# A change to a kernel

A Trainium2 kernel in raw Bass. Each change is traced through the code before it is run; then its result is given, and at the end why.

## The kernel

This version passes the check below. Parts that the changes do not touch are left out, as marked.

~~~python
from contextlib import ExitStack
import concourse.bass as bass
from concourse import mybir
P = 128
# ... lines 5 to 10 stand in the diff
RMAX = bass.bass_isa.ReduceOp.max
MAGIC = 12582912.0
BIG = 3.0e38
HEADS, TOP_K_RATIO = 4, 0.3
LN_EPS, RMS_EPS, Q_EPS = 1e-5, 1e-6, 1e-5
def build(nc, x, ctx_h, Wq, Wk, gamma_raw, w_gate, w_up, w_down, out):
    B, N, D = x.shape
    DM = ctx_h.shape[2]
    F = w_gate.shape[0]
    NT = N // P
    KD = D // P
    NU = F // 512
    KF = F // P
    TILES = B * NT
    GROUP = 2048
    K_TOP = max(1, int(N * TOP_K_RATIO))
    SIM_SCALE = 1.0 / (float(DM // HEADS) ** 0.5 * HEADS)
# ... lines 28 to 33 stand in the diff
        def sb(name, shape, dt=F32):
            return stack.enter_context(nc.sbuf_tensor(name, shape, dt))
        def ps(name, shape, dt=F32):
            return stack.enter_context(nc.psum_tensor(name, shape, dt))
        def sem(name):
            return stack.enter_context(nc.semaphore(name))
        X = sb("X", [P, B, NT, D])
        C = sb("C", [P, B, NT, DM])
        WgT = sb("WgT", [P, F // P, KD, P], BF16)
        WuT = sb("WuT", [P, F // P, KD, P], BF16)
        WdT = sb("WdT", [P, KF, D], BF16)
        identf = sb("identf", [P, P])
        onesf = sb("onesf", [P, P])
        wqk = sb("wqk", [P, 2, DM])
        M = sb("M", [P, DM])
        iota8 = sb("iota8", [P, 8])
        halfc = sb("halfc", [P, 8])
        gam = sb("gam", [P, 8])
        wsum = sb("wsum", [P, 3, 4])
        wm = sb("wm", [P, 3])
        ws = sb("ws", [P, 3])
        S0 = sb("S0", [P, 4 * GROUP])
        S1 = sb("S1", [P, 4 * GROUP])
        wq_b = sb("wq_b", [P, 2, GROUP], BF16)
# ... lines 58 to 74 stand in the diff
        mvx = sb("mvx", [P, NT, 2])
# ... lines 76 to 92 stand in the diff
        hsc = sb("hsc", [P, 8])
        qh = sb("qh", [P, 4])
        dh = sb("dh", [P, 4])
        G = [ps(f"G{k}", [P, 512]) for k in range(2)]
        U = [ps(f"U{k}", [P, 512]) for k in range(2)]
        DN = ps("DN", [P, 512])
# ... lines 99 to 104 stand in the diff
        s_xin = [sem(f"s_xin{k}") for k in range(B)]
        s_win = [[sem(f"s_win{w}_{g}") for g in range(4)] for w in range(3)]
        s_const = sem("s_const")
# ... lines 108 to 114 stand in the diff
        s_msb = sem("s_msb")
# ... lines 116 to 118 left out
        hT_ready = sem("hT_ready")
        gt_psum = sem("gt_psum")
        GT_ready = sem("GT_ready")
        sim_psum = sem("sim_psum")
        sim_ready = sem("sim_ready")
# ... lines 124 to 131 stand in the diff
        miss_ready = sem("miss_ready")
# ... lines 133 to 136 left out
        x1_ready = sem("x1_ready")
# ... lines 138 to 143 stand in the diff
        xqT_ready = [sem(f"xqT_ready{k}") for k in range(NT)]
        g_psum = sem("g_psum")
        u_psum = sem("u_psum")
        silu_done = sem("silu_done")
        mul_done = sem("mul_done")
        ssh_ready = sem("ssh_ready")
        amh_ready = sem("amh_ready")
        hcoef = sem("hcoef")
# ... lines 152 to 155 left out
        final_done = sem("final_done")
# ... lines 157 to 162 stand in the diff
            sp.dma_start(wqk[:, 0, :], Wq).then_inc(s_small, 16)
            sp.dma_start(wqk[:, 1, :], Wk).then_inc(s_small, 16)
            sp.dma_start(gam[:, 0:1], gamma_raw.to_broadcast([P, 1])).then_inc(s_small, 16)
            sp.dma_start(X[:, 0], x[0].rearrange("(t p) d -> p t d", p=P)).then_inc(s_xin[0], 16)
            for w, src in ((0, w_gate), (1, w_up)):
                for g in range(4):
                    sp.dma_start(STAGE[w][:, g * GROUP:(g + 1) * GROUP].rearrange("p (c d) -> p c d", d=D),
                                 src[g * 512:(g + 1) * 512, :].rearrange("(c p) d -> p c d", p=P)
                                 ).then_inc(s_win[w][g], 16)
            for k in range(1, B):
                sp.dma_start(X[:, k], x[k].rearrange("(t p) d -> p t d", p=P)).then_inc(s_xin[k], 16)
            n = 0
            for w, dst in ((0, WgT), (1, WuT), (2, None)):
                for g in range(4):
                    sp.wait_ge(s_wq, n + 1)
                    if n >= 1:
                        sp.wait_ge(s_wtg[(n - 1) % 2], 16 * ((n - 1) // 2 + 1))
                    if w < 2:
                        o = dst[:, 4 * g:4 * g + 4].rearrange("p c k m -> p (c k) m")
                    else:
                        o = WdT[:, :, g * P:(g + 1) * P]
                    sp.dma_start_transpose(o, wq_b[:, n % 2, :]).then_inc(s_wtg[n % 2], 16)
                    if w == 0:
                        sp.dma_start(S0[:, g * GROUP:(g + 1) * GROUP],
                                     w_down[g * P:(g + 1) * P, :]).then_inc(s_win[2][g], 16)
                    n += 1
            def xq(a):
                for j in range(NT):
                    sp.wait_ge(qx_ready, NT * a + j + 1)
                    if a:
                        sp.wait_ge(u_psum, NU * (NT * (a - 1) + j + 1))
                    sp.dma_start_transpose(xqT[:, j], qx[:, j, :]).then_inc(xqT_ready[j], 16)
            def store(i):
                sp.wait_ge(final_done, i + 1)
                b, t = divmod(i, NT)
                sp.dma_start(out[b, t * P:(t + 1) * P, :], X[:, b, t, :]).then_inc(s_out, 16)
            xq(0)
            for i in range(TILES):
                if i % NT == NT - 1 and i + 1 < TILES:
                    xq(i // NT + 1)
                sp.wait_ge(hq_ready, i + 1)
# ... lines 204 to 208 left out
            store(TILES - 2)
            store(TILES - 1)
            sp.wait_ge(s_out, 16 * TILES)
        @block.tensor
        def _(pe):
            def pre(a):
                if a:
                    pe.wait_ge(sim_ready, NT * a)
                for j in range(NT):
                    last = nc.tensor.transpose(AT[:, j * P:(j + 1) * P], C[:, a, j, :], identf[:, :])
# ... lines 219 to 253 stand in the diff
                u = NU * i + n
                if n == 0:
                    pe.wait_ge(xqT_ready[t], 16 * (b + 1))
                if u >= 2:
                    pe.wait_ge(silu_done, u - 1)
                for k in range(KD):
                    last = nc.tensor.matmul(G[u % 2][:, :], xqT[:, t, k, :], WgT[:, 4 * n:4 * n + 4, k, :],
                                            start=(k == 0), stop=(k == KD - 1))
                last.then_inc(g_psum, 1)
                if u >= 2:
                    pe.wait_ge(mul_done, u - 1)
# ... lines 265 to 267 left out
                last.then_inc(u_psum, 1)
            def down(i):
# ... lines 270 to 272 left out
                for k in range(KF):
                    last = nc.tensor.matmul(DN[:, :], hqT[:, i % 2, k, :], WdT[:, k, :],
                                            start=(k == 0), stop=(k == KF - 1))
                last.then_inc(down_psum, 1)
            pe.wait_ge(s_small, 48)
            pe.wait_ge(s_const, 5)
            nc.tensor.matmul(TR[:, 0:DM], wqk[:, 0, :], wqk[:, 1, :], start=True, stop=True).then_inc(s_m, 1)
            pe.wait_ge(s_ctx, 16)
# ... lines 281 to 307 stand in the diff
        def _(act):
# ... lines 309 to 364 stand in the diff
                act.wait_ge(g_psum, u + 1)
                if n == 0:
                    act.wait_ge(xcoef, b + 1)
                if u >= 2:
                    act.wait_ge(mul_done, u - 1)
                A(sg[:, u % 2, :], G[u % 2][:, :], ACT.Silu, scale=gsc[:, b % 2, t:t + 1]).then_inc(silu_done, 1)
            def squares(i, half):
                act.wait_ge(mul_done, NU * i + 2 * half + 2)
                if i >= 4 and half == 0:
                    act.wait_ge(hcoef, i - 3)
                A(junk_a[:, 2 * (i % 2) + half, :], h[:, i % 2, half * 1024:(half + 1) * 1024], ACT.Square,
                  accum_out=ssh[:, i % 4, half:half + 1]).then_inc(ssh_ready, 1)
            def scale_h(i):
                act.wait_ge(hcoef, i + 1)
                if i:
# ... lines 380 to 397 stand in the diff
            A(M[:, :], TR[:, 0:DM], ACT.Copy, scale=SIM_SCALE).then_inc(s_msb, 1)
            evac_hT(0)
            evac_GT(0)
# ... lines 401 to 423 stand in the diff
                        squares(i - 1, 1)
                    if n == 2:
# ... lines 426 to 433 stand in the diff
        def _(dve):
            V = nc.vector
            def sim_stats(a, js):
                for j in js:
                    dve.wait_ge(sim_ready, NT * a + j + 1)
                    V.bn_stats(bns[:, j, :], sim[:, j, :])
                dve.drain()
                for j in js:
                    last = V.bn_aggr(mvs[:, j, :], bns[:, j, :])
                last.then_inc(simstat, 1)
            def x_stats(a, js):
                if js[0] == 0:
                    dve.wait_ge(s_xin[a], 16)
                for j in js:
                    V.bn_stats(bnx[:, j, :], X[:, a, j, :])
                dve.drain()
# ... lines 450 to 472 stand in the diff
                V.tensor_reduce(miss[:, 0:1], idx, AX.X, ALU.max, apply_absolute_value=True)
                dve.drain()
                V.tensor_scalar(miss[:, 1:2], miss[:, 0:1], 4.0, None, ALU.is_gt).then_inc(miss_ready, 1)
            def threshold(a):
                V.tensor_scalar(idx, c_fin, -1.0, float(K_TOP - 1), ALU.mult, ALU.add)
                dve.drain()
                V.tensor_scalar(idx, idx, 0.0, 7.0, ALU.max, ALU.min)
# ... lines 480 to 486 left out
            def masked(a):
                for j in range(NT):
                    dve.wait_ge(sig_ready, NT * a + j + 1)
                    V.scalar_tensor_tensor(sig[:, j, :], sim[:, j, :], thr[:, j:j + 1], sig[:, j, :],
                                           ALU.is_ge, ALU.mult).then_inc(a_ready, 1)
            def x1(a):
# ... lines 493 to 534 stand in the diff
                lo, hi, mid, c, up, dl, dr = (brk[:, k:k + 1] for k in range(7))
                with dve.If(missed != 0):
                    for j in range(NT):
                        V.tensor_reduce(lo, sim[:, j, :], AX.X, ALU.min)
                        V.tensor_reduce(hi, sim[:, j, :], AX.X, ALU.max)
                        V.tensor_reduce(dl, sim[:, j, :], AX.X, ALU.max, apply_absolute_value=True)
# ... lines 541 to 545 left out
                        with dve.Fori(0, BISECTIONS):
                            V.tensor_scalar(dl, lo, 0.5, None, ALU.mult)
                            dve.drain()
                            V.scalar_tensor_tensor(mid, hi, 0.5, dl, ALU.mult, ALU.add)
                            dve.drain()
                            V.tensor_scalar(mask[:, :], sim[:, j, :], mid, None, ALU.is_ge, ALU.add, accum_out=c)
                            dve.drain()
                            V.tensor_scalar(up, c, float(K_TOP), None, ALU.is_ge)
                            V.tensor_scalar(dr, c, float(K_TOP), None, ALU.is_lt)
                            dve.drain()
# ... lines 556 to 562 stand in the diff
                dve.wait_ge(silu_done, u + 1)
# ... lines 564 to 577 stand in the diff
                dve.wait_ge(down_psum, i + 1)
                dve.wait_ge(hcoef, i + 1)
                V.scalar_tensor_tensor(X[:, b, t, :], DN[:, :], dh[:, i % 4:i % 4 + 1], X[:, b, t, :],
                                       ALU.mult, ALU.add).then_inc(final_done, 1)
            def w_scale(w):
                dve.wait_ge(s_wtot, w + 1)
                V.tensor_reduce(wm[:, w:w + 1], DN[:, 0:4], AX.X, ALU.add)
                dve.drain()
# ... lines 586 to 595 stand in the diff
                                    ALU.add, ALU.min)
                    dve.drain()
# ... lines 598 to 626 stand in the diff
        def _(pool):
            G_ = nc.gpsimd
            rsq, root, recip = halfc[:, 0:1], halfc[:, 1:2], halfc[:, 2:3]
            def bc(col, n):
                return col.to_broadcast([P, n])
            G_.memset(identf[:, :], 0.0)
# ... lines 633 to 644 left out
            def sigmoids(a, js):
                for j in js:
                    pool.wait_ge(sim_ready, NT * a + j + 1)
                    G_.tensor_scalar(sig[:, j, :], sig[:, j, :], gam[:, 2:3], gam[:, 2:3],
                                     ALU.mult, ALU.add).then_inc(sig_ready, 1)
            def first_threshold(a):
                pool.wait_ge(simstat, 2 * a + 2)
# ... lines 652 to 670 stand in the diff
                    G_.tensor_scalar(thr_t, nthr, -1.0, 0.0, ALU.mult, ALU.add).then_inc(thr_dve, 1)
            def ln_coef(a):
                pool.wait_ge(xstat, 2 * a + 2)
                G_.tensor_scalar(lnc[:, 3, :], mvx[:, :, 1], LN_EPS, 1.0, ALU.add, ALU.mult)
                pool.drain()
                G_.tensor_tensor(lnc[:, 0, :], lnc[:, 3, :], bc(rsq, NT), ALU.pow)
                pool.drain()
                G_.tensor_scalar(lnc[:, 3, :], lnc[:, 0, :], gam[:, 3:4], 0.0, ALU.mult, ALU.add)
                pool.drain()
# ... lines 680 to 689 stand in the diff
                for j in range(NT):
# ... lines 691 to 809 stand in the diff
# ... lines 810 to 828 left out
~~~

## The check

Each version is built for the chip and then run in the instruction-level simulator with its race detector on. The run must end, and the outputs must be finite and agree with the reference within bounds. A version can fail by a data race, a semaphore race, a deadlock, NaN or inf, wrong values, a read of memory that it has not written, or a refusal by the build. The simulator fills memory that was never written with NaN and refuses most reads of bytes that still belong to an earlier tile.

## Change 1, to the kernel above

~~~diff
--- before.py
+++ after.py
@@ -5,6 +5,7 @@
 F32 = mybir.dt.float32
 BF16 = mybir.dt.bfloat16
 I32 = mybir.dt.int32
+I8 = mybir.dt.int8
 ALU = mybir.AluOpType
 ACT = mybir.ActivationFunctionType
 AX = mybir.AxisListType
@@ -28,6 +29,7 @@
     AIM = K_TOP - 4.5
     START_Z = 0.525
     STEPS = (1 / 170, 1 / 250, 1 / 250, 1 / 500)
+    LEAD = 4
     BISECTIONS = 300
     assert NT == 4 and DM == P and NU == 4 and N == D == 512
     with ExitStack() as stack:
@@ -58,17 +60,19 @@
         S0b = S0[:, :].bitcast(BF16)
         hq = S0b[:, 0:2 * F].rearrange("p (a f) -> p a f", a=2)
         hqT = S0b[:, 2 * F:4 * F].rearrange("p (a k m) -> p a k m", a=2, k=KF)
-        sg = S0[:, 2 * F:2 * F + 1024].rearrange("p (a f) -> p a f", a=2)
-        junk_a = S0b[:, 4 * F + 2048:6 * F + 2048].rearrange("p (a f) -> p a f", a=4)
+        junk_w = WdT[:, :, :].rearrange("p k d -> p (k d)").rearrange("p (g f) -> p g f", g=4)
         h = S1[:, 0:2 * F].rearrange("p (a f) -> p a f", a=2)
         yh = S1[:, 2 * F:3 * F]
-        hT = sb("hT", [P, 2, N])
-        GT = sb("GT", [P, 2, N])
+        sg = S1[:, 3 * F:3 * F + 1024].rearrange("p (a f) -> p a f", a=2)
+        junk_a = S1[:, 3 * F + 1024:4 * F].bitcast(I8).rearrange("p (a f) -> p a f", a=4)
+        hT = sb("hT", [P, N])
+        GT = sb("GT", [P, N])
         sim = sb("sim", [P, NT, N])
+        xc = sb("xc", [P, NT, N])
         sig = sb("sig", [P, NT, N])
         mask = sb("mask", [P, N])
         below = sb("below", [P, N])
-        junk_s = sb("junk_s", [P, NT, N], BF16)
+        junk_s = sb("junk_s", [P, NT, N], I8)
         qx = sb("qx", [P, NT, D], BF16)
         xqT = sb("xqT", [P, NT, KD, P], BF16)
         bnx = sb("bnx", [P, NT, 6])
@@ -76,17 +80,18 @@
         bns = sb("bns", [P, NT, 6])
         mvs = sb("mvs", [P, NT, 2])
         lnc = sb("lnc", [P, 4, NT])
-        srch = sb("srch", [P, 12, NT])
-        sd, nthr, thr_t, sdg2, sdg3, cs, cnt, step_t, c_fin, idx, thr, ptmp = (srch[:, k, :] for k in range(12))
+        srch = sb("srch", [P, 8, NT])
+        sd, nthr, thr_t, cs, c_fin, idx, thr, ptmp = (srch[:, k, :] for k in range(8))
         m8 = sb("m8", [P, NT, 8])
         pick = sb("pick", [P, NT, 8])
         miss = sb("miss", [P, 2])
         flag = sb("flag", [P, 2])
         brk = sb("brk", [P, 8])
         xs = sb("xs", [P, 12, NT])
-        sumx, nmean, ssx, amx, rs, rr, inv_x, t0_x, t1_x, qsx, xs_u1, xs_u2 = (xs[:, k, :] for k in range(12))
+        sumx, nmean, ssx, amx, var_x, rr, m_x, dx, inv_x, qsx, su_x = (xs[:, k, :] for k in range(11))
         gsc = sb("gsc", [P, 2, NT])
         usc = sb("usc", [P, 2, NT])
+        su2 = sb("su2", [P, 2, NT])
         ssh = sb("ssh", [P, 4, 2])
         am4 = sb("am4", [P, 4, NU])
         amh = sb("amh", [P, 4])
@@ -99,6 +104,7 @@
         AT = ps("AT", [P, 512])
         SIM = ps("SIM", [P, 512])
         TR = ps("TR", [P, 512])
+        TRB = [TR, SIM]
         SB = [SIM, AT]
         s_small = sem("s_small")
         s_ctx = sem("s_ctx")
@@ -108,7 +114,9 @@
         s_wabs = sem("s_wabs")
         s_wtot = sem("s_wtot")
         s_wscale = sem("s_wscale")
-        s_wy = sem("s_wy")
+        s_wy_act = sem("s_wy_act")
+        s_wy_pool = sem("s_wy_pool")
+        dve_step = sem("dve_step")
         s_wq = sem("s_wq")
         s_wtg = [sem(f"s_wtg{k}") for k in range(2)]
         s_m = sem("s_m")
@@ -124,8 +132,6 @@
         sig_ready = sem("sig_ready")
         xstat = sem("xstat")
         simstat = sem("simstat")
-        lncoef = sem("lncoef")
-        lnx_ready = sem("lnx_ready")
         thr_act = sem("thr_act")
         thr_dve = sem("thr_dve")
         cnt_act = sem("cnt_act")
@@ -138,6 +144,8 @@
         xc_ready = sem("xc_ready")
         ssx_ready = sem("ssx_ready")
         amx_ready = sem("amx_ready")
+        rr_ready = sem("rr_ready")
+        qsx_ready = sem("qsx_ready")
         xcoef = sem("xcoef")
         yx_ready = sem("yx_ready")
         qx_ready = sem("qx_ready")
@@ -157,6 +165,11 @@
         s_out = sem("s_out")
         STAGE = [S0, S1, S0]
         block = stack.enter_context(nc.Block())
+        def attention_slot(attn, slot):
+            for a in range(1, B):
+                k = slot + LEAD - NU * NT * (a - 1)
+                if LEAD <= k < NU * NT + LEAD or (a > 1 and 0 <= k < LEAD):
+                    attn(a, k)
         @block.sync
         def _(sp):
             sp.dma_start(C[:, :, :, :], ctx_h.rearrange("b (t p) d -> p b t d", p=P)).then_inc(s_ctx, 16)
@@ -219,35 +232,36 @@
                 last.then_inc(ctxT_psum, 1)
             def pre_g(a):
                 pe.wait_ge(hT_ready, a + 1)
-                nc.tensor.matmul(AT[:, :], M[:, :], hT[:, a % 2, :], start=True, stop=True).then_inc(gt_psum, 1)
+                nc.tensor.matmul(AT[:, :], M[:, :], hT[:, :], start=True, stop=True).then_inc(gt_psum, 1)
             def sims(a, js):
                 for j in js:
                     if j == js[0]:
                         pe.wait_ge(GT_ready, a + 1)
                     if j >= 2:
                         pe.wait_ge(sim_ready, NT * a + j - 1)
-                    elif a:
-                        pe.wait_ge(sim_ready, NT * a)
-                    nc.tensor.matmul(SB[j % 2][:, :], GT[:, a % 2, j * P:(j + 1) * P], hT[:, a % 2, :],
+                    elif a and j == 0:
+                        pe.wait_ge(x1_ready, NT * a)
+                    nc.tensor.matmul(SB[j % 2][:, :], GT[:, j * P:(j + 1) * P], hT[:, :],
                                      start=True, stop=True).then_inc(sim_psum, 1)
             def a_transposes(a):
                 pe.wait_ge(a_ready, NT * a + NT)
                 for j in range(NT):
-                    if NT * a + j:
-                        pe.wait_ge(x1_ready, NT * a + j)
+                    if NT * a + j >= 2:
+                        pe.wait_ge(x1_ready, NT * a + j - 1)
                     for s in range(NT):
-                        last = nc.tensor.transpose(TR[:, s * P:(s + 1) * P], sig[:, s, j * P:(j + 1) * P], identf[:, :])
+                        last = nc.tensor.transpose(TRB[j % 2][:, s * P:(s + 1) * P], sig[:, s, j * P:(j + 1) * P],
+                                                   identf[:, :])
                     last.then_inc(aT_psum, 1)
-            def attn(a, s):
-                if s == 0:
+            def attn(a, k):
+                if k == 0:
                     sims(a, (0, 1))
-                if s == 1:
+                elif k == 1:
                     sims(a, (2, 3))
-                if s == 8 and a + 1 < B:
+                elif k == 8 and a + 1 < B:
                     pre(a + 1)
-                if s == 9 and a + 1 < B:
+                elif k == 10 and a + 1 < B:
                     pre_g(a + 1)
-                if s == 14:
+                elif k == 15:
                     a_transposes(a)
             def gate_up(i, n):
                 b, t = divmod(i, NT)
@@ -281,27 +295,32 @@
             pre(0)
             pe.wait_ge(s_msb, 1)
             pre_g(0)
-            sims(0, (0, 1))
-            sims(0, (2, 3))
-            for w in range(3):
-                if w == 2:
-                    for s in range(2, 14):
-                        attn(0, s)
+            attn(0, 0)
+            attn(0, 1)
+            def w_total(w):
                 pe.wait_ge(s_wabs, 4 * (w + 1))
                 if w:
                     pe.wait_ge(s_wscale, w)
                 nc.tensor.matmul(DN[:, 0:4], onesf[:, :], wsum[:, w, :], start=True, stop=True).then_inc(s_wtot, 1)
-            attn(0, 14)
-            pe.wait_ge(s_wtg[0], 16 * 6)
-            pe.wait_ge(s_wtg[1], 16 * 6)
+            w_total(0)
+            w_total(1)
+            attn(0, 8)
+            attn(0, 10)
+            attn(0, 15)
+            attn(1, 0)
+            attn(1, 1)
+            w_total(2)
+            pe.wait_ge(s_wtg[0], 16 * 4)
+            pe.wait_ge(s_wtg[1], 16 * 4)
             for i in range(TILES):
-                b, t = divmod(i, NT)
                 for n in range(NU):
                     gate_up(i, n)
                     if n == 1 and i >= 2:
+                        if i == 2:
+                            pe.wait_ge(s_wtg[0], 16 * 6)
+                            pe.wait_ge(s_wtg[1], 16 * 6)
                         down(i - 2)
-                    if b + 1 < B:
-                        attn(b + 1, NU * t + n)
+                    attention_slot(attn, NU * i + n)
             down(TILES - 2)
             down(TILES - 1)
         @block.scalar
@@ -309,56 +328,38 @@
             A = nc.scalar.activation
             def evac_hT(a):
                 act.wait_ge(ctxT_psum, a + 1)
-                A(hT[:, a % 2, :], AT[:, :], ACT.Copy).then_inc(hT_ready, 1)
+                A(hT[:, :], AT[:, :], ACT.Copy).then_inc(hT_ready, 1)
             def evac_GT(a):
                 act.wait_ge(gt_psum, a + 1)
-                A(GT[:, a % 2, :], AT[:, :], ACT.Copy).then_inc(GT_ready, 1)
+                A(GT[:, :], AT[:, :], ACT.Copy).then_inc(GT_ready, 1)
             def sims(a, js):
                 for j in js:
                     act.wait_ge(sim_psum, NT * a + j + 1)
-                    if a:
-                        act.wait_ge(qx_ready, NT * (a - 1) + j + 1)
+                    if a and j == 0:
                         act.wait_ge(aT_psum, NT * a)
                         act.wait_ge(w_ready, NT * a)
                     A(sim[:, j, :], SB[j % 2][:, :], ACT.Copy)
                     A(sig[:, j, :], SB[j % 2][:, :], ACT.Tanh, scale=0.5).then_inc(sim_ready, 1)
-            def counts(a, r, js):
-                for j in js:
-                    if j == js[0]:
-                        act.wait_ge(thr_act, 2 * a + r + 1)
+            def counts(a, r):
+                act.wait_ge(thr_act, 4 * a + r + 1)
+                for j in range(NT):
                     A(junk_s[:, j, :], sim[:, j, :], ACT.Sign, bias=nthr[:, j:j + 1],
                       accum_out=cs[:, j:j + 1]).then_inc(cnt_act, 1)
-            def lnx(a, js):
-                act.wait_ge(lncoef, a + 1)
-                for j in js:
-                    A(X[:, a, j, :], X[:, a, j, :], ACT.Identity, bias=lnc[:, 2, j:j + 1],
-                      scale=lnc[:, 1, j:j + 1]).then_inc(lnx_ready, 1)
             def x_squares(a):
                 for j in range(NT):
                     act.wait_ge(xc_ready, NT * a + j + 1)
-                    A(junk_s[:, j, :], sim[:, j, :], ACT.Square, accum_out=ssx[:, j:j + 1]).then_inc(ssx_ready, 1)
-            def x_scale(a):
-                act.wait_ge(xcoef, a + 1)
-                act.wait_ge(amx_ready, NT * a + NT)
-                for j in range(NT):
-                    A(sim[:, j, :], sim[:, j, :], ACT.Identity, bias=halfc[:, 3:4],
-                      scale=qsx[:, j:j + 1]).then_inc(yx_ready, 1)
-            def attn(a, s):
-                if s < 2:
-                    sims(a, (2 * s, 2 * s + 1))
-                elif s in (3, 4):
-                    counts(a, 0, (2 * (s - 3), 2 * (s - 3) + 1))
-                elif s in (5, 6):
-                    counts(a, 1, (2 * (s - 5), 2 * (s - 5) + 1))
-                elif s in (7, 8):
-                    lnx(a, (2 * (s - 7), 2 * (s - 7) + 1))
-                elif s == 9 and a + 1 < B:
+                    A(junk_s[:, j, :], xc[:, j, :], ACT.Square, accum_out=ssx[:, j:j + 1]).then_inc(ssx_ready, 1)
+            def attn(a, k):
+                if k < 2:
+                    sims(a, (2 * k, 2 * k + 1))
+                elif k in (3, 5, 7, 9):
+                    counts(a, (k - 3) // 2)
+                elif k == 10 and a + 1 < B:
                     evac_hT(a + 1)
-                elif s == 10 and a + 1 < B:
+                elif k == 12 and a + 1 < B:
                     evac_GT(a + 1)
-                elif s == 15:
+                elif k == 16:
                     x_squares(a)
-                    x_scale(a)
             def silu(i, n):
                 b, t = divmod(i, NT)
                 u = NU * i + n
@@ -380,18 +381,16 @@
                     act.wait_ge(hq_ready, i)
                 A(yh, h[:, i % 2, :], ACT.Identity, bias=halfc[:, 3:4],
                   scale=qh[:, i % 4:i % 4 + 1]).then_inc(yh_ready, 1)
-            def w_abs(w):
-                for g in range(4):
+            def w_abs(w, groups):
+                for g in groups:
                     act.wait_ge(s_win[w][g], 16)
-                    A(wabs_out(g), STAGE[w][:, g * GROUP:(g + 1) * GROUP], ACT.Abs,
+                    A(junk_w[:, g, :], STAGE[w][:, g * GROUP:(g + 1) * GROUP], ACT.Abs,
                       accum_out=wsum[:, w, g:g + 1]).then_inc(s_wabs, 1)
-            def wabs_out(g):
-                return WdT[:, 4 * g:4 * g + 4, :].rearrange("p k d -> p (k d)")
-            def w_scale(w):
+            def w_scale(w, groups):
                 act.wait_ge(s_wscale, w + 1)
-                for g in range(4):
+                for g in groups:
                     seg = STAGE[w][:, g * GROUP:(g + 1) * GROUP]
-                    A(seg, seg, ACT.Identity, bias=halfc[:, 3:4], scale=ws[:, w:w + 1]).then_inc(s_wy, 1)
+                    A(seg, seg, ACT.Identity, bias=halfc[:, 3:4], scale=ws[:, w:w + 1]).then_inc(s_wy_act, 1)
             act.wait_ge(s_small, 48)
             A(gam[:, 1:2], gam[:, 0:1], ACT.Tanh, scale=0.5).then_inc(s_gam, 1)
             act.wait_ge(s_m, 1)
@@ -401,23 +400,24 @@
             attn(0, 0)
             attn(0, 1)
             act.wait_ge(s_const, 5)
-            w_abs(0)
-            w_scale(0)
             attn(0, 3)
-            attn(0, 4)
-            w_abs(1)
+            w_scale(0, (0,))
             attn(0, 5)
-            attn(0, 6)
-            w_scale(1)
+            w_scale(0, (1,))
             attn(0, 7)
-            attn(0, 8)
+            w_abs(1, (0, 1))
             attn(0, 9)
+            w_abs(1, (2, 3))
+            w_scale(1, (0, 1))
             attn(0, 10)
-            w_abs(2)
-            w_scale(2)
-            attn(0, 15)
+            attn(0, 12)
+            w_abs(2, (0, 1))
+            attn(0, 16)
+            w_abs(2, (2, 3))
+            attn(1, 0)
+            attn(1, 1)
+            attn(1, 3)
             for i in range(TILES):
-                b, t = divmod(i, NT)
                 for n in range(NU):
                     silu(i, n)
                     if n == 0 and i:
@@ -426,8 +426,7 @@
                         squares(i, 0)
                         if i:
                             scale_h(i - 1)
-                    if b + 1 < B:
-                        attn(b + 1, NU * t + n)
+                    attention_slot(attn, NU * i + n)
             squares(TILES - 1, 1)
             scale_h(TILES - 1)
         @block.vector
@@ -450,23 +449,27 @@
                 for j in js:
                     last = V.bn_aggr(mvx[:, j, :], bnx[:, j, :])
                 last.then_inc(xstat, 1)
-            def counts(a, r, js):
-                for j in js:
-                    V.tensor_scalar(mask[:, :], sim[:, j, :], thr_t[:, j:j + 1], None, ALU.is_ge, ALU.add,
-                                    accum_out=cnt[:, j:j + 1])
-                    dve.drain()
-            def update(r):
-                V.scalar_tensor_tensor(step_t, cnt, AIM, (sdg2, sdg3)[r - 2], ALU.subtract, ALU.mult)
-                dve.drain()
-                V.tensor_tensor(thr_t, thr_t, step_t, ALU.add)
-                dve.drain()
-            def rank8(j, t_col):
-                V.tensor_scalar(mask[:, :], sim[:, j, :], t_col, None, ALU.is_ge, ALU.add,
-                                accum_out=c_fin[:, j:j + 1])
-                dve.drain()
-                V.scalar_tensor_tensor(below[:, :], mask[:, :], -BIG, sim[:, j, :], ALU.mult, ALU.add)
-                dve.drain()
-                V.max(m8[:, j, :], below[:, :])
+            chain = [0]
+            def mark(ins):
+                ins.then_inc(dve_step, 1)
+                chain[0] += 1
+                return chain[0]
+            def rank_count(j, t_col):
+                return mark(V.tensor_scalar(mask[:, :], sim[:, j, :], t_col, None, ALU.is_ge, ALU.add,
+                                            accum_out=c_fin[:, j:j + 1]))
+            def rank_below(j):
+                return mark(V.scalar_tensor_tensor(below[:, :], mask[:, :], -BIG, sim[:, j, :], ALU.mult, ALU.add))
+            def rank_max(j):
+                return mark(V.max(m8[:, j, :], below[:, :]))
+            def rank(a, j, between):
+                if j == 0:
+                    dve.wait_ge(thr_dve, a + 1)
+                n = rank_count(j, thr_t[:, j:j + 1])
+                between()
+                dve.wait_ge(dve_step, n)
+                n = rank_below(j)
+                dve.wait_ge(dve_step, n)
+                rank_max(j)
             def note_misses(a):
                 V.tensor_scalar(idx, c_fin, AIM, None, ALU.subtract)
                 dve.drain()
@@ -493,42 +496,49 @@
                 for j in range(NT):
                     dve.wait_ge(w_ready, NT * a + j + 1)
                     dve.wait_ge(aT_psum, NT * a + j + 1)
-                    V.scalar_tensor_tensor(X[:, a, j, :], TR[:, :], 1.0, X[:, a, j, :], ALU.mult, ALU.add,
+                    V.scalar_tensor_tensor(X[:, a, j, :], TRB[j % 2][:, :], 1.0, X[:, a, j, :], ALU.mult, ALU.add,
                                            accum_out=sumx[:, j:j + 1]).then_inc(x1_ready, 1)
             def x_absmax(a):
                 for j in range(NT):
                     dve.wait_ge(xc_ready, NT * a + j + 1)
-                    V.tensor_reduce(amx[:, j:j + 1], sim[:, j, :], AX.X, ALU.max,
-                                    apply_absolute_value=True).then_inc(amx_ready, 1)
-            def attn(a, s):
-                if s in (1, 2):
-                    sim_stats(a, (2 * s - 2, 2 * s - 1))
-                elif s in (3, 4):
-                    x_stats(a, (2 * s - 6, 2 * s - 5))
-                elif s in (7, 8):
-                    if s == 7:
-                        dve.wait_ge(thr_dve, a + 1)
-                    counts(a, 2, (2 * s - 14, 2 * s - 13))
-                    if s == 8:
-                        update(2)
-                elif s in (9, 10):
-                    counts(a, 3, (2 * s - 18, 2 * s - 17))
-                    if s == 10:
-                        update(3)
-                elif s in (11, 12):
-                    for j in (2 * s - 22, 2 * s - 21):
-                        rank8(j, thr_t[:, j:j + 1])
-                    if s == 12:
+                    V.tensor_reduce(amx[:, j:j + 1], xc[:, j, :], AX.X, ALU.max, apply_absolute_value=True)
+                dve.drain()
+            def x_coef(a):
+                dve.wait_ge(rr_ready, a + 1)
+                V.tensor_tensor(m_x, rr, amx, ALU.mult)
+                dve.drain()
+                V.tensor_scalar(dx, m_x, Q_EPS, 1.0 / 127.0, ALU.max, ALU.mult)
+                dve.drain()
+                V.reciprocal(inv_x, dx)
+                dve.drain()
+                V.tensor_tensor(qsx, rr, inv_x, ALU.mult).then_inc(qsx_ready, 1)
+                V.tensor_scalar(gsc[:, a % 2, :], dx, wm[:, 0:1], None, ALU.mult)
+                V.tensor_scalar(usc[:, a % 2, :], dx, wm[:, 1:2], None, ALU.mult)
+                dve.drain()
+                V.scalar_tensor_tensor(su2[:, a % 2, :], usc[:, a % 2, :], 1.0 / F, usc[:, a % 2, :],
+                                       ALU.mult, ALU.mult).then_inc(xcoef, 1)
+            def attn(a, k, between=None):
+                if k == 1:
+                    sim_stats(a, (0, 1))
+                elif k == 2:
+                    sim_stats(a, (2, 3))
+                elif k in (4, 6):
+                    x_stats(a, (k - 4, k - 3))
+                elif k in (10, 11, 12, 13):
+                    rank(a, k - 10, between or (lambda: None))
+                    if k == 13:
                         dve.drain()
                         note_misses(a)
-                elif s == 13:
+                elif k == 14:
                     general_path(a)
                     threshold(a)
                     masked(a)
-                elif s == 14:
+                elif k == 15:
                     x1(a)
-                elif s == 15:
+                elif k == 16:
                     x_absmax(a)
+                elif k == 17:
+                    x_coef(a)
             def general_path(a):
                 dve.wait_ge(flag_ready, a + 1)
                 missed = dve.value_load(flag[0:1, 0:1].bitcast(I32))
@@ -556,7 +566,12 @@
                             V.copy_predicated(lo, up.bitcast(I32), mid)
                             V.copy_predicated(hi, dr.bitcast(I32), mid)
                             dve.drain()
-                        rank8(j, hi)
+                        V.tensor_scalar(mask[:, :], sim[:, j, :], hi, None, ALU.is_ge, ALU.add,
+                                        accum_out=c_fin[:, j:j + 1])
+                        dve.drain()
+                        V.scalar_tensor_tensor(below[:, :], mask[:, :], -BIG, sim[:, j, :], ALU.mult, ALU.add)
+                        dve.drain()
+                        V.max(m8[:, j, :], below[:, :])
                         dve.drain()
             def mul(i, n):
                 u = NU * i + n
@@ -564,14 +579,14 @@
                 dve.wait_ge(u_psum, u + 1)
                 if n == 0 and i >= 2:
                     dve.wait_ge(yh_ready, i - 1)
-                seg = h[:, i % 2, n * 512:(n + 1) * 512]
-                V.tensor_tensor(seg, U[u % 2][:, :], sg[:, u % 2, :], ALU.mult).then_inc(mul_done, 1)
-                dve.drain()
-                V.tensor_reduce(am4[:, i % 4, n:n + 1], seg, AX.X, ALU.max, apply_absolute_value=True)
+                V.tensor_tensor(h[:, i % 2, n * 512:(n + 1) * 512], U[u % 2][:, :], sg[:, u % 2, :],
+                                ALU.mult).then_inc(mul_done, 1)
+            def h_absmax(i, n):
+                dve.wait_ge(mul_done, NU * i + n + 1)
+                V.tensor_reduce(am4[:, i % 4, n:n + 1], h[:, i % 2, n * 512:(n + 1) * 512], AX.X, ALU.max,
+                                apply_absolute_value=True)
                 if n == NU - 1:
                     dve.drain()
-                    if i >= 4:
-                        dve.wait_ge(hcoef, i - 3)
                     V.tensor_reduce(amh[:, i % 4:i % 4 + 1], am4[:, i % 4, :], AX.X, ALU.max).then_inc(amh_ready, 1)
             def final(i):
                 b, t = divmod(i, NT)
@@ -586,10 +601,18 @@
                 V.tensor_scalar(wm[:, w:w + 1], wm[:, w:w + 1], 1.0 / (F * D), Q_EPS, ALU.mult, ALU.max)
                 dve.drain()
                 V.reciprocal(ws[:, w:w + 1], wm[:, w:w + 1]).then_inc(s_wscale, 1)
-            def w_quant(w):
-                for g in range(4):
+            def w_abs(w, groups):
+                for g in groups:
+                    dve.wait_ge(s_win[w][g], 16)
+                    V.tensor_reduce(wsum[:, w, g:g + 1], STAGE[w][:, g * GROUP:(g + 1) * GROUP], AX.X, ALU.add,
+                                    apply_absolute_value=True).then_inc(s_wabs, 1)
+            def w_quant(w, groups):
+                for g in groups:
                     n = 4 * w + g
-                    dve.wait_ge(s_wy, n + 1)
+                    if w < 2 and g < 2:
+                        dve.wait_ge(s_wy_act, 2 * w + g + 1)
+                    else:
+                        dve.wait_ge(s_wy_pool, (2 * w + g - 1) if w < 2 else (4 + g + 1))
                     if n >= 2:
                         dve.wait_ge(s_wtg[n % 2], 16 * (n // 2))
                     V.tensor_scalar(wq_b[:, n % 2, :], STAGE[w][:, g * GROUP:(g + 1) * GROUP], -MAGIC, 1.0,
@@ -598,29 +621,38 @@
                     V.tensor_scalar(wq_b[:, n % 2, :], wq_b[:, n % 2, :], -1.0, None, ALU.max).then_inc(s_wq, 1)
             attn(0, 1)
             attn(0, 2)
-            attn(0, 3)
             attn(0, 4)
+            attn(0, 6)
+            w_abs(0, range(4))
             w_scale(0)
-            w_quant(0)
+            w_quant(0, range(4))
+            for k in range(10, 13):
+                attn(0, k)
             w_scale(1)
-            attn(0, 7)
-            attn(0, 8)
-            w_quant(1)
-            for s in range(9, 13):
-                attn(0, s)
-            w_scale(2)
             attn(0, 13)
             attn(0, 14)
-            w_quant(2)
+            w_quant(1, (0, 1))
             attn(0, 15)
+            w_quant(1, (2, 3))
+            attn(0, 16)
+            attn(0, 17)
+            attn(1, 1)
+            attn(1, 2)
+            w_scale(2)
             for i in range(TILES):
-                b, t = divmod(i, NT)
                 for n in range(NU):
+                    u = NU * i + n
                     mul(i, n)
+                    before = (lambda: h_absmax((u - 1) // NU, (u - 1) % NU)) if u else (lambda: None)
+                    ranked = any(10 <= u + LEAD - NU * NT * (a - 1) < 14 for a in range(1, B))
+                    if not ranked:
+                        before()
                     if n == 2 and i >= 2:
                         final(i - 2)
-                    if b + 1 < B:
-                        attn(b + 1, NU * t + n)
+                    attention_slot(lambda a, k: attn(a, k, before), u)
+                    if u < 4:
+                        w_quant(2, (u,))
+            h_absmax(TILES - 1, NU - 1)
             final(TILES - 2)
             final(TILES - 1)
         @block.gpsimd
@@ -652,19 +684,17 @@
                 G_.tensor_tensor(sd, mvs[:, :, 1], bc(root, NT), ALU.pow)
                 pool.drain()
                 G_.tensor_scalar(ptmp, sd, -START_Z, 0.0, ALU.mult, ALU.add)
-                G_.tensor_scalar(sdg2, sd, STEPS[2], 0.0, ALU.mult, ALU.add)
-                G_.tensor_scalar(sdg3, sd, STEPS[3], 0.0, ALU.mult, ALU.add)
                 pool.drain()
                 G_.tensor_tensor(nthr, ptmp, mvs[:, :, 0], ALU.subtract).then_inc(thr_act, 1)
             def update(a, r):
-                pool.wait_ge(cnt_act, NT * (2 * a + r) + NT)
+                pool.wait_ge(cnt_act, NT * (4 * a + r) + NT)
                 g = STEPS[r] / 2
                 G_.tensor_scalar(ptmp, cs, N - 2 * AIM, g, ALU.add, ALU.mult)
                 pool.drain()
                 G_.tensor_tensor(ptmp, ptmp, sd, ALU.mult)
                 pool.drain()
                 last = G_.tensor_tensor(nthr, nthr, ptmp, ALU.subtract)
-                if r == 0:
+                if r < 3:
                     last.then_inc(thr_act, 1)
                 else:
                     pool.drain()
@@ -680,10 +710,15 @@
                 G_.tensor_scalar(lnc[:, 1, :], lnc[:, 3, :], 1.0, 1.0, ALU.mult, ALU.add)
                 G_.tensor_tensor(lnc[:, 2, :], lnc[:, 3, :], mvx[:, :, 0], ALU.mult)
                 pool.drain()
-                G_.tensor_scalar(lnc[:, 2, :], lnc[:, 2, :], -1.0, 0.0, ALU.mult, ALU.add).then_inc(lncoef, 1)
+                G_.tensor_scalar(lnc[:, 2, :], lnc[:, 2, :], -1.0, 0.0, ALU.mult, ALU.add)
+                pool.drain()
+            def lnx(a, js):
+                for j in js:
+                    G_.tensor_scalar(X[:, a, j, :], X[:, a, j, :], lnc[:, 1, j:j + 1], lnc[:, 2, j:j + 1],
+                                     ALU.mult, ALU.add)
             def add_a(a):
-                for j in range(NT):
-                    pool.wait_ge(lnx_ready, NT * a + j + 1)
+                pool.drain()
+                for j in range(NT):
                     pool.wait_ge(a_ready, NT * a + j + 1)
                     G_.tensor_tensor(X[:, a, j, :], X[:, a, j, :], sig[:, j, :], ALU.add).then_inc(w_ready, 1)
             def centre(a):
@@ -691,119 +726,111 @@
                     pool.wait_ge(x1_ready, NT * a + j + 1)
                     G_.tensor_scalar(nmean[:, j:j + 1], sumx[:, j:j + 1], -1.0 / D, 0.0, ALU.mult, ALU.add)
                     pool.drain()
-                    G_.tensor_scalar(sim[:, j, :], X[:, a, j, :], nmean[:, j:j + 1], 1.0,
+                    G_.tensor_scalar(xc[:, j, :], X[:, a, j, :], nmean[:, j:j + 1], 1.0,
                                      ALU.add, ALU.mult).then_inc(xc_ready, 1)
-            def x_coef(a):
+            def x_rr(a):
                 pool.wait_ge(ssx_ready, NT * a + NT)
-                pool.wait_ge(amx_ready, NT * a + NT)
-                G_.tensor_scalar(t0_x, ssx, 1.0 / D, 0.0, ALU.mult, ALU.add)
-                pool.drain()
-                G_.tensor_scalar(t1_x, t0_x, LN_EPS, 1.0, ALU.add, ALU.mult)
-                pool.drain()
-                G_.tensor_tensor(rs, t1_x, bc(rsq, NT), ALU.pow)
-                pool.drain()
-                G_.tensor_tensor(xs_u1, rs, rs, ALU.mult)
-                pool.drain()
-                G_.tensor_tensor(xs_u1, xs_u1, t0_x, ALU.mult)
-                pool.drain()
-                G_.tensor_scalar(xs_u1, xs_u1, RMS_EPS, 1.0, ALU.add, ALU.mult)
-                pool.drain()
-                G_.tensor_tensor(xs_u2, xs_u1, bc(rsq, NT), ALU.pow)
-                pool.drain()
-                G_.tensor_tensor(rr, rs, xs_u2, ALU.mult)
-                pool.drain()
-                G_.tensor_tensor(t1_x, rr, amx, ALU.mult)
-                pool.drain()
-                G_.tensor_scalar(t1_x, t1_x, Q_EPS, None, ALU.max)
-                pool.drain()
-                G_.tensor_tensor(inv_x, t1_x, bc(recip, NT), ALU.pow)
-                G_.tensor_scalar(xs_u1, t1_x, 1.0 / 127.0, 0.0, ALU.mult, ALU.add)
-                pool.drain()
-                G_.tensor_tensor(xs_u2, rr, inv_x, ALU.mult)
-                if a >= 2:
-                    pool.wait_ge(hcoef, NT * (a - 1))
-                    pool.wait_ge(silu_done, NU * NT * (a - 1))
-                G_.tensor_scalar(gsc[:, a % 2, :], xs_u1, wm[:, 0:1], 0.0, ALU.mult, ALU.add)
-                G_.tensor_scalar(usc[:, a % 2, :], xs_u1, wm[:, 1:2], 0.0, ALU.mult, ALU.add)
-                pool.drain()
-                G_.tensor_scalar(qsx, xs_u2, 127.0, 0.0, ALU.mult, ALU.add).then_inc(xcoef, 1)
+                G_.tensor_scalar(var_x, ssx, (1.0 + RMS_EPS) / D, LN_EPS * RMS_EPS, ALU.mult, ALU.add)
+                pool.drain()
+                G_.tensor_tensor(rr, var_x, bc(rsq, NT), ALU.pow).then_inc(rr_ready, 1)
             def x_round(a):
-                for j in range(NT):
-                    pool.wait_ge(yx_ready, NT * a + j + 1)
+                pool.wait_ge(qsx_ready, a + 1)
+                for j in range(NT):
+                    G_.tensor_scalar(xc[:, j, :], xc[:, j, :], qsx[:, j:j + 1], MAGIC, ALU.mult, ALU.add)
+                    pool.drain()
                     if a:
                         pool.wait_ge(xqT_ready[j], 16 * a)
-                    G_.tensor_scalar(qx[:, j, :], sim[:, j, :], -MAGIC, 1.0, ALU.add, ALU.mult).then_inc(qx_ready, 1)
+                    G_.tensor_scalar(qx[:, j, :], xc[:, j, :], -MAGIC, 1.0, ALU.add, ALU.mult).then_inc(qx_ready, 1)
             def any_miss(a):
                 pool.wait_ge(miss_ready, a + 1)
                 G_.partition_all_reduce(flag[:, 0:1], miss[:, 1:2], P, RMAX).then_inc(flag_ready, 1)
-            def attn(a, s):
-                if s == 1:
+            def attn(a, k):
+                if k == 1:
                     sigmoids(a, (0, 1))
-                elif s == 2:
+                elif k == 2:
                     sigmoids(a, (2, 3))
                     first_threshold(a)
-                elif s == 4:
-                    update(a, 0)
-                elif s == 5:
+                elif k in (3, 5, 7, 9):
+                    update(a, (k - 3) // 2)
+                elif k == 8:
                     ln_coef(a)
-                elif s == 6:
-                    update(a, 1)
-                elif s == 12:
+                elif k in (10, 12):
+                    lnx(a, (k - 10, k - 9))
+                elif k == 13:
                     any_miss(a)
-                elif s == 13:
+                elif k == 14:
                     add_a(a)
-                elif s == 14:
+                elif k == 15:
                     centre(a)
-                elif s == 15:
-                    x_coef(a)
+                elif k == 16:
+                    x_rr(a)
+                elif k == 18:
                     x_round(a)
             def h_coef(i):
                 b, t = divmod(i, NT)
                 c = i % 4
-                su = usc[:, b % 2, t:t + 1]
-                k = [hsc[:, n:n + 1] for n in range(8)]
+                su, su2f = usc[:, b % 2, t:t + 1], su2[:, b % 2, t:t + 1]
+                v0, v1, r, sr, m, inv = (hsc[:, n:n + 1] for n in range(6))
+                if t == 0:
+                    pool.wait_ge(xcoef, b + 1)
                 pool.wait_ge(ssh_ready, 2 * i + 2)
+                G_.tensor_scalar(v0, ssh[:, c, 0:1], su2f, RMS_EPS, ALU.mult, ALU.add)
+                pool.drain()
+                G_.tensor_scalar(v1, ssh[:, c, 1:2], su2f, v0, ALU.mult, ALU.add)
+                pool.drain()
+                G_.tensor_tensor(r, v1, rsq, ALU.pow)
+                pool.drain()
+                G_.tensor_tensor(sr, r, su, ALU.mult)
+                pool.drain()
                 pool.wait_ge(amh_ready, i + 1)
-                G_.tensor_tensor(k[0], ssh[:, c, 0:1], ssh[:, c, 1:2], ALU.add)
-                pool.drain()
-                G_.tensor_scalar(k[1], k[0], su, su, ALU.mult, ALU.mult)
-                G_.tensor_tensor(k[5], amh[:, c:c + 1], su, ALU.mult)
-                pool.drain()
-                G_.tensor_scalar(k[2], k[1], 1.0 / F, RMS_EPS, ALU.mult, ALU.add)
-                pool.drain()
-                G_.tensor_tensor(k[3], k[2], rsq, ALU.pow)
-                pool.drain()
-                G_.tensor_tensor(k[6], k[5], k[3], ALU.mult)
-                G_.tensor_tensor(k[4], k[3], su, ALU.mult)
-                pool.drain()
-                G_.tensor_scalar(k[6], k[6], Q_EPS, None, ALU.max)
-                pool.drain()
-                G_.tensor_tensor(k[7], k[6], recip, ALU.pow)
+                G_.tensor_scalar(m, amh[:, c:c + 1], sr, Q_EPS, ALU.mult, ALU.max)
+                pool.drain()
+                G_.tensor_tensor(inv, m, recip, ALU.pow)
                 if i >= 4:
                     pool.wait_ge(final_done, i - 3)
-                G_.tensor_scalar(dh[:, c:c + 1], k[6], 1.0 / 127.0, wm[:, 2:3], ALU.mult, ALU.mult)
-                pool.drain()
-                G_.tensor_scalar(qh[:, c:c + 1], k[7], k[4], 127.0, ALU.mult, ALU.mult).then_inc(hcoef, 1)
+                G_.tensor_scalar(dh[:, c:c + 1], m, 1.0 / 127.0, wm[:, 2:3], ALU.mult, ALU.mult)
+                pool.drain()
+                G_.tensor_scalar(qh[:, c:c + 1], inv, sr, 127.0, ALU.mult, ALU.mult).then_inc(hcoef, 1)
             def h_round(i):
                 pool.wait_ge(yh_ready, i + 1)
                 if i >= 2:
                     pool.wait_ge(hqT_ready[i % 2], 16 * (i // 2))
                 G_.tensor_scalar(hq[:, i % 2, :], yh, -MAGIC, 1.0, ALU.add, ALU.mult).then_inc(hq_ready, 1)
-            for s in range(13):
-                attn(0, s)
+            def w_scale(w, groups):
+                pool.wait_ge(s_wscale, w + 1)
+                for g in groups:
+                    seg = STAGE[w][:, g * GROUP:(g + 1) * GROUP]
+                    G_.tensor_scalar(seg, seg, ws[:, w:w + 1], MAGIC, ALU.mult, ALU.add).then_inc(s_wy_pool, 1)
+            attn(0, 1)
+            attn(0, 2)
+            attn(0, 3)
+            w_scale(0, (2,))
+            attn(0, 5)
+            w_scale(0, (3,))
+            attn(0, 7)
+            attn(0, 8)
+            attn(0, 9)
+            attn(0, 10)
+            attn(0, 12)
+            w_scale(1, (2, 3))
             attn(0, 13)
             attn(0, 14)
-            pool.wait_ge(s_wscale, 3)
             attn(0, 15)
+            attn(0, 16)
+            attn(0, 18)
+            attn(1, 1)
+            attn(1, 2)
+            attn(1, 3)
+            w_scale(2, range(4))
             for i in range(TILES):
-                b, t = divmod(i, NT)
                 for n in range(NU):
                     if n == 1 and i:
                         h_coef(i - 1)
-                    if n == 2 and i:
+                    if n == 3 and i:
+                        if i == 1:
+                            pool.wait_ge(s_wq, 12)
                         h_round(i - 1)
-                    if b + 1 < B:
-                        attn(b + 1, NU * t + n)
+                    attention_slot(attn, NU * i + n)
             h_coef(TILES - 1)
             h_round(TILES - 1)
 _INS = ["x", "ctx_512", "L0_xattn_Wq", "L0_xattn_Wk", "L0_xattn_gamma_raw", "L0_ffn_w_gate", "L0_ffn_w_up",
~~~

### Trace

1. Hunks in order.
- Names: I8 and LEAD=4 are added.
- Buffers: `sg` and `junk_a` move into S1[3F:4F]. `junk_w` views WdT. hT and GT become single. `xc` is new and `junk_s` becomes int8. srch shrinks to 8 rows and xs is renamed. su2 is new.
- PSUM: TRB=[TR, SIM].
- Semaphores: s_wy splits into s_wy_act and s_wy_pool. dve_step, rr_ready and qsx_ready are new. lncoef and lnx_ready go.
- Schedule: `attention_slot` is new.
- PE: single hT/GT, alternating transpose banks, `w_total`, and a new prologue. The wait before the loop falls from 16*6 to 16*4 on each s_wtg.
- ACT: four counts, no lnx, no x_scale, and split w_abs/w_scale.
- DVE: `rank` on dve_step, `x_coef`, a later `h_absmax`, its own w_abs, and w_quant by groups. Groups of w=2 run inside the tile loop.
- Pool: lnx, x_rr, x_round, a shorter h_coef, and w_scale.
- SP: no hunk between old lines 162 and 219. The offset is +13 after the hunk at 157 and again at 219, so the SP program is unchanged.

2. Space. xc adds 8192 bytes. hT and GT lose 4096 and junk_s loses 2048, so the growth is about 2048. The parts free of B are S0+S1 65536, weights 49152, wq_b 8192, hT+GT 4096, sim+xc+sig 24576, mask+below 4096, junk_s 2048, qx+xqT 8192, and identf, onesf, M and wqk 2560. They sum to 168448. X and C take 10240*B. With B=4 that is 209408 plus about 1.6 KiB of small tiles, below about 212,800. B is not printed, so the total stays open for larger B.

3. Views. F=2048. S1 holds 8192 floats: h 0:4096, yh 4096:6144, sg 6144:7168, junk_a 7168:8192. The last is 4096 bytes, four rows of 1024 int8, which matches `h[..., half * 1024:...]`. The views do not overlap.

4. AT, SIM and TR. Could sims(1) overwrite SIM under x1(0)? j=0 waits `x1_ready, NT * a` = 4, which covers the SIM reads of j=1 and j=3. j=1 writes AT and follows GT_ready 2, incremented by the ACT copy out of AT. In a_transposes(1), j=0 waits x1_ready 3, which is x1(0)'s second read of TR (j=2). j=1 waits 4. The banks are held apart.

5. Single hT and GT. evac_hT(1) follows ctxT_psum 2. The PE issues those transposes after sims(0), and the Trainium skill's tensor-engine page says MATMULs complete in program order, so the reads of hT are over. GT is rewritten after gt_psum 2, by the same order. This closes.

6. s_wabs has two incrementing engines. Can ACT's w_abs(1) fill the wait for 4? ACT first runs `w_scale(0, (0,))`, which waits s_wscale 1. That needs s_wtot 1, hence w_total(0) past its wait for 4. For the wait of 8, ACT's w_abs(2) follows evac_GT(1), and gt_psum 2 is issued after w_total(1). Both waits have one set of possible increments.

7. s_wy thresholds. w=0 gives act 1, 2 and pool 1, 2. w=1 gives act 3, 4 and pool 3, 4. w=2 gives pool 5 to 8. Pool increments 1, 1, 2, 4, and ACT increments 1, 1, 2. The counts agree.

8. dve_step. rank_below(j) waits for its count. rank_count(j+1) overwrites mask only after rank_below(j) was waited for. rank_below(j+1) waits for a later value than the one rank_max(j) adds, so `below` is free. This closes.

9. Prologue progress. Pool updates 0 to 3 wait cnt_act 4, 8, 12, 16, and ACT counts wait thr_act 1 to 4. DVE w_quant(0) g=1 needs ACT's second w_scale, which follows counts(0,1). That needs update(0,0), then cnt_act 4. DVE w_scale(1) needs w_total(1), fed by ACT w_abs(1) after counts 2 and 3, and these need nothing later from DVE. Pool w_scale(1) and any_miss follow. x1(0) gets w_ready from add_a and aT_psum from attn(0,15). ACT w_abs(2) needs s_win[2], which SP issues after the w=0 transposes. No cycle stands here.

10. Entering the tile loop. Is s_wq far enough for SP to reach xq(0)? The only increment is the `.then_inc(s_wq, 1)` in w_quant. Before the loop DVE calls w_quant(0, range(4)), w_quant(1, (0, 1)) and w_quant(1, (2, 3)), so s_wq = 8.

11. SP runs `for w, dst in ((0, WgT), (1, WuT), (2, None))` with `sp.wait_ge(s_wq, n + 1)`, n from 0 to 11. At n=8 it waits for s_wq 9. `xq(0)` stands after this whole loop, so it needs s_wq 12. That body is printed without a gap.

12. DVE in the loop at i=0, n=0 (u=0) calls `mul(i, n)` first, then at the end `if u < 4: w_quant(2, (u,))`. mul waits `silu_done, u + 1` = 1 and u_psum 1. silu_done 1 comes from ACT silu(0,0), which waits `g_psum, u + 1` = 1. g_psum 1 comes from gate_up(0,0), which waits `pe.wait_ge(xqT_ready[t], 16 * (b + 1))` = 16 on xqT_ready[0].

13. xqT_ready[0] is incremented only by `sp.dma_start_transpose(xqT[:, j], ...)` inside xq. SP sits at s_wq >= 9, and the ninth increment is w_quant(2, (0,)), behind mul(0,0). The ring is SP → DVE → ACT → PE → SP. Could another path fill s_wq? Pool only waits on it (`pool.wait_ge(s_wq, 12)` at i=1). ACT and PE do not increment it. Nothing breaks the ring.

14. Does the old order differ here? It called w_quant(2) before the loop, so s_wq reached 12 first. The new PE wait of 16*4 is satisfied by eight transposes, but xqT_ready is not. The relaxed PE wait does not help.

15. Could a race come earlier in the prologue? X is touched by Pool lnx after xstat 2 from bn_stats, by add_a after a drain, by DVE after w_ready, and by Pool centre after x1_ready. xc goes centre → squares/absmax → x_round; x_round waits qsx_ready, which follows rr_ready (ssx complete) and the drained absmax. junk_w in WdT is written by ACT w_abs before s_wabs 12 and s_wscale 3, ahead of any w=2 transpose. nthr for a=1 is rewritten after cnt_act 16. None is found.

16. Weighing: the ring of step 13 holds on every schedule, at the first tile, before any new in-loop access matters. The forecast is a deadlock, with SP stuck waiting for s_wq 9 and DVE stuck in mul(0,0).

Verdict before the run: it deadlocks (chance of passing: 3 in 100).

### Result

The version deadlocked.

~~~text
DeadlockException: Deadlock detected!
simulate(): machine quiescent with 41 timeline(s) still parked — deadlock:
  core 0 I-1430: parked on SemWait { wait: SyncWait { sync_type: semaphore, id: 162, ant_name: Some("g_psum"), wait_mode: sem_ge_imm, wait_value: Some(1), wait_reg: None }, receive_overhead_ns: 4 }
  core 0 I-2197: parked on SemWait { wait: SyncWait { sync_type: semaphore, id: 164, ant_name: Some("silu_done"), wait_mode: sem_ge_imm, wait_value: Some(1), wait_reg: None }, receive_overhead_ns: 11 }
  core 0 I-297: parked on SemWait { wait: SyncWait { sync_type: semaphore, id: 158, ant_name: Some("xqT_ready0"), wait_mode: sem_ge_imm, wait_value: Some(16), wait_reg: None }, receive_overhead_ns: 29 }
~~~

## Trying a fix

Steps 10 to 13 of the trace found this ring. The message shows waits of it: `g_psum` at 1, `silu_done` at 1 and `xqT_ready0` at 16, all for the first tile. SP must transpose `qx` after the gate and up weights, before it waits for `s_wq` 9.

~~~diff
--- before.py
+++ after.py
@@ -186,5 +186,13 @@
                 sp.dma_start(X[:, k], x[k].rearrange("(t p) d -> p t d", p=P)).then_inc(s_xin[k], 16)
             n = 0
+            def xq(a):
+                for j in range(NT):
+                    sp.wait_ge(qx_ready, NT * a + j + 1)
+                    if a:
+                        sp.wait_ge(u_psum, NU * (NT * (a - 1) + j + 1))
+                    sp.dma_start_transpose(xqT[:, j], qx[:, j, :]).then_inc(xqT_ready[j], 16)
             for w, dst in ((0, WgT), (1, WuT), (2, None)):
+                if w == 2:
+                    xq(0)
                 for g in range(4):
                     sp.wait_ge(s_wq, n + 1)
@@ -200,15 +208,8 @@
                                      w_down[g * P:(g + 1) * P, :]).then_inc(s_win[2][g], 16)
                     n += 1
-            def xq(a):
-                for j in range(NT):
-                    sp.wait_ge(qx_ready, NT * a + j + 1)
-                    if a:
-                        sp.wait_ge(u_psum, NU * (NT * (a - 1) + j + 1))
-                    sp.dma_start_transpose(xqT[:, j], qx[:, j, :]).then_inc(xqT_ready[j], 16)
             def store(i):
                 sp.wait_ge(final_done, i + 1)
                 b, t = divmod(i, NT)
                 sp.dma_start(out[b, t * P:(t + 1) * P, :], X[:, b, t, :]).then_inc(s_out, 16)
-            xq(0)
             for i in range(TILES):
                 if i % NT == NT - 1 and i + 1 < TILES:
~~~

`xq(0)` needs `qx_ready` 1 to 4, which rest on DVE and Pool work before the tile loop and on no w=2 transpose. Then mul(0,0) can run, `s_wq` reaches 12 at u=3, and Pool waits for that before writing `hq`. PE's wait for 16*6 still guards WdT. All transposes stay on SP. The remaining risk is a race or wrong values in the tile loop, which the deadlock hid, or in left-out lines; a pass is likelier. Chance of passing: 80 in 100.

The patched version passed the check.

The run confirms that the ring is gone and that no second fault showed in the simulator; the patched version was not run on a chip. The patch cures the fault and gives up nothing of the change. "SP must transpose `qx` after the gate and up weights" is too strict: DVE's work up to `x_coef(0)` needs the transposes n = 0 to 5, so `xq(0)` could also stand before n = 6.

## Why change 1 failed

The deciding rule is in the code: each engine's program runs its waits in order, and a ring of semaphore waits that nothing outside it can increment never ends. What protected these lines was the place of `w_quant(2)` before the tile loop, where it did not need `xq(0)`. A chip would hang too (not run); the Trainium skill's page on hangs names unsatisfiable semaphore waits as a cause.

The trace in hindsight. Steps 10 to 13 decided the case and hold. Step 14 rightly noted that lowering the PE wait to `16*4` does not help. The patched version leaves untouched the views, banks, `s_wabs`, `s_wy` and `dve_step` lines of steps 3 to 8, so its pass agrees with those steps in the simulator. Step 2 left the space total open because B is not printed; the kernel reached simulation, so it was built.

To carry over. When a producer's work is moved later, as into a loop, recount the semaphore at the old place and check every in-order consumer for a wait on the moved increments that stands ahead of something the producer needs before it reaches them.
